# A change to a kernel

A Trainium2 kernel in raw Bass. Each change is traced through the code before it is run; then its result is given, and at the end why.

## The inputs

From the reference program:

~~~python
kernel_name = 'mk_perceiver_d1_seqx_r4_8ff76c'
~~~

The reference program's inputs, by name, type and shape:

~~~text
x: float32 [128, 32, 256]
ctx_768: float32 [128, 257, 192]
L0_xattn_Wq: float32 [256, 256]
L0_xattn_bq: float32 [256]
L0_xattn_Wkv: float32 [512, 192]
L0_xattn_bkv: float32 [512]
L0_xattn_Wo: float32 [256, 256]
L0_xattn_bo: float32 [256]
L0_attn_in_gamma: float32 [256]
L0_attn_gate_W: float32 [8, 48, 32]
L0_attn_cand_W: float32 [8, 48, 32]
L0_attn_out_W: float32 [8, 32, 48]
L0_attn_gate_beta_raw: float32 [8, 48]
L0_attn_gate_theta: float32 [8, 48]
L0_attn_cand_beta_raw: float32 [8, 48]
L0_attn_cand_theta: float32 [8, 48]
L0_attn_ff_gamma: float32 [256]
L0_attn_ffg_W: float32 [682, 256]
L0_attn_ffu_W: float32 [682, 256]
L0_attn_ffd_W: float32 [256, 682]
L0_ffn_router_w: float32 [256, 8]
L0_ffn_router_b: float32 [8]
L0_ffn_w1: float32 [8, 256, 2048]
L0_ffn_w2: float32 [8, 1024, 256]
~~~

## The kernel

This version passes the check below. Parts that the changes do not touch are left out, as marked.

~~~python
from contextlib import ExitStack
import numpy as np
import concourse.bass as bass
from concourse import mybir
F32 = mybir.dt.float32
F32R = mybir.dt.float32r
I32 = mybir.dt.int32
U32 = mybir.dt.uint32
ALU = mybir.AluOpType
ACT = mybir.ActivationFunctionType
AXX = mybir.AxisListType.X
P = 128
B, L, D = 128, 32, 256
# ... lines 14 to 18 left out
GB = P // L
NG = B // GB
SPLIT = ((0, 0), (0, 1), (1, 0))
EPS = 1e-5
NE = 8
FI = D * 4 * 2 // 3
# ... lines 25 to 30 stand in the diff
HB, HI = 32, 48
RMS_MIN = 1e-12
ROUND = 1.5 * 2 ** 23
def at_least(eng, sem, value):
    if isinstance(value, int) and value <= 0:
        return
    eng.wait_ge(sem, value)
# ... lines 38 to 42 left out
class Plan:
    def __init__(self, nc, base, end):
        self.nc, self.at, self.end = nc, base, end
    def tensor(self, name, shape, dtype=F32):
        size = int(np.prod(shape[1:])) * 4
        self.at = (self.at + 31) // 32 * 32
        t = self.nc.alloc_sbuf_tensor_at(name, list(shape), dtype, offset=self.at)
        self.at += size
        assert self.at <= self.end, (name, self.at, self.end)
        return t
def build(nc, T, out):
    ctx = ExitStack()
    with ctx:
        def sem(name):
            return ctx.enter_context(nc.semaphore(name))
        x1_scr = nc.dram_tensor("x1_scr", (B * L, D), F32, kind="Internal").ap()
        vlast_scr = nc.dram_tensor("vlast_scr", (B, D), F32, kind="Internal").ap()
        base, end = nc.sbuf_base, nc.sbuf_usable_end
        keep = Plan(nc, base, end)
        ident = keep.tensor("ident", [P, P])
# ... lines 63 to 73 stand in the diff
        fu = top.tensor("fu", [P, 2, FI])
        fd = top.tensor("fd", [P, NF, D])
        rw = top.tensor("rw", [P, 2, NE])
        rb = top.tensor("rb", [P, NE])
        braw = top.tensor("braw", [P, 6])
        thr = top.tensor("thr", [P, 6])
        beta = top.tensor("beta", [P, 6])
        nthr = top.tensor("nthr", [P, 6])
        ebase = top.tensor("ebase", [P, 6])
        gam = [top.tensor(f"gam{i}", [P, 2]) for i in range(2)]
        gam1 = [top.tensor(f"gam1{i}", [P, 2]) for i in range(2)]
        moe_end = top.at
        first = Plan(nc, top.at, end)
        raw = top.tensor("raw", [P, WE])
# ... lines 88 to 90 left out
        cxl = first.tensor("cxl", [CK, 2, B])
        bvl = first.tensor("bvl", [P, D])
        vlast = first.tensor("vlast", [P, D])
        att = Plan(nc, keep.at, top_at)
# ... lines 95 to 124 left out
        on = [att.tensor(f"on{i}", [P, GB, 64]) for i in range(2)]
# ... lines 126 to 136 left out
        d_const = sem("d_const")
        d_cx = [sem(f"d_cx{i}") for i in range(2)]
        d_vb = [sem(f"d_vb{i}") for i in range(2)]
        d_xin = [sem(f"d_xin{i}") for i in range(2)]
        d_xres = [sem(f"d_xres{i}") for i in range(2)]
        d_x1 = [sem(f"d_x1{i}") for i in range(2)]
        d_vlast = sem("d_vlast")
        vl_mm, kv_mm, s_mm, pT_mm, o_mm = (sem(n) for n in ("vl_mm", "kv_mm", "s_mm", "pT_mm", "o_mm"))
        xT_mm, q_mm, oT_mm, out_mm = (sem(n) for n in ("xT_mm", "q_mm", "oT_mm", "out_mm"))
        k_ev, p_ex, pT0_ev = (sem(n) for n in ("k_ev", "p_ex", "pT0_ev"))
        xT_ev, q_ev, oT_ev = (sem(n) for n in ("xT_ev", "q_ev", "oT_ev"))
        vl_ev, mx, v_ev, pT1_ev, o_ev, rinv_ok, xsum_ok = (
            sem(n) for n in ("vl_ev", "mx", "v_ev", "pT1_ev", "o_ev", "rinv_ok", "xsum_ok"))
        st_ok, mv_ok, xn_ok = (sem(n) for n in ("st_ok", "mv_ok", "xn_ok"))
        pad_ok, wh_ok, wl_ok, ch_ok, cl_ok, kl_ok, ql_ok = (
            sem(n) for n in ("pad_ok", "wh_ok", "wl_ok", "ch_ok", "cl_ok", "kl_ok", "ql_ok"))
        c_ok, qbd_ok, ol_ok, on_ok, x1o_ok, var_ok, rstd_ok = (
            sem(n) for n in ("c_ok", "qbd_ok", "ol_ok", "on_ok", "x1o_ok", "var_ok", "rstd_ok"))
        consts = [(cxl, "cxl"), (wvl, "wvl"), (ident, "ident"), (wk, "wk"), (wv, "wv"), (wq, "wq"),
# ... lines 156 to 168 stand in the diff
                slot(k * 2 + 1, 1, False, False)
                slot(k * 2 + 2, 0, False, False)
            slot(NG - 1, (NG - 1) % 2, False, True)
        wsplit = Plan(nc, keep.at, end).tensor("wsplit", [P, 2, 2, WE], F32R)
        ff = Plan(nc, keep.at, keep.at + 2 * WE * 4)
        def ff_parts(name, shape):
            return [ff.tensor(f"{name}_{c}", shape, F32R) for c in ("hi", "lo")]
        fg_s, fu_s = ff_parts("fg_s", [P, 2, FI]), ff_parts("fu_s", [P, 2, FI])
        fnT = [ff_parts(f"fnT{i}", [P, 2, 2, P]) for i in range(2)]
        ff = Plan(nc, keep.at + 2 * WE * 4, top_at)
        gw = [ff.tensor(f"gw{i}", [P, 4, P]) for i in range(2)]
        ow = ff.tensor("ow", [P, 3, D])
        xr = ff.tensor("xr", [P, 2, D])
# ... lines 182 to 191 left out
        fT = ff.tensor("fT", [P, NF, 2, P])
        xmt = ff.tensor("xmt", [P, 2, D])
        xmT = ff.tensor("xmT", [P, 2, 2, P])
        st = {c: [ff.tensor(f"st{c}{i}", [P, 6]) for i in range(2)] for c in "AB"}
        mv2 = {c: ff.tensor(f"mv2{c}", [P, 2, 2]) for c in "AB"}
        small = {n: ff.tensor(n, [P, 2]) for n in
                 ("veA", "rsA", "veB", "rsB", "ssA", "smA", "spA", "scA", "ssB", "smB", "spB", "scB")}
# ... lines 199 to 204 stand in the diff
        lmax, lsum, maxp, best, posf = (moe.tensor(n, [P, NT]) for n in ("lmax", "lsum", "maxp", "best", "posf"))
        lsh, lex, oneh, rank, tot, cum, exc = (moe.tensor(n, [P, NT * NE]) for n in (
            "lsh", "lex", "oneh", "rank", "tot", "cum", "exc"))
        cnt, tlf, tiles, ctile, base_e, shift = (moe.tensor(n, [P, NE]) for n in (
            "cnt", "tlf", "tiles", "ctile", "base_e", "shift"))
        pos = moe.tensor("pos", [P, NT], I32)
        cmp7, alt7 = (moe.tensor(n, [P, NS, NE - 1]) for n in ("cmp7", "alt7"))
        expf, parf = (moe.tensor(n, [P, NS]) for n in ("expf", "parf"))
# ... lines 213 to 228 stand in the diff
        d_zero, d_mc, d_w = sem("d_zero"), sem("d_mc"), sem("d_w")
        z_ok, w_ready, d_sort = sem("z_ok"), sem("w_ready"), sem("d_sort")
        w0_ok, d_we = sem("w0_ok"), [sem(f"d_we{i}") for i in range(WP)]
# ... lines 232 to 244 stand in the diff
            step(0, 0, True, False)
            with eng.Fori(0, (NS - 3) // 2) as k:
                step(k * 2 + 1, 1, False, False)
                step(k * 2 + 2, 0, False, False)
            step(NS - 2, (NS - 2) % 2, False, False)
            step(NS - 1, (NS - 1) % 2, False, True)
# ... lines 251 to 255 left out
        d_ff, d_x, d_vec = sem("d_ff"), sem("d_x"), sem("d_vec")
        c2, be_ok, eb_ok, ez_ok, h0_ok = (sem(n) for n in ("c2", "be_ok", "eb_ok", "ez_ok", "h0_ok"))
        fh_ok, fl_ok, fnl_ok, w0l_ok = (sem(n) for n in ("fh_ok", "fl_ok", "fnl_ok", "w0l_ok"))
        stA_ok, mvA_ok, veA_ok, rsA_ok, xl_ok, ssA_ok, smA_ok, spA_ok, scA_ok, xr_ok = (sem(n) for n in (
            "stA_ok", "mvA_ok", "veA_ok", "rsA_ok", "xl_ok", "ssA_ok", "smA_ok", "spA_ok", "scA_ok", "xr_ok"))
        xrT_mm, xrT_ev, gc_mm, gc_ev, pot_ok, rnd_ok, spk_ok, mem_ok = (sem(n) for n in (
            "xrT_mm", "xrT_ev", "gc_mm", "gc_ev", "pot_ok", "rnd_ok", "spk_ok", "mem_ok"))
        zw_ok, zc_ok, h_ok, gru_mm, xa_ok, add_ok = (sem(n) for n in (
            "zw_ok", "zc_ok", "h_ok", "gru_mm", "xa_ok", "add_ok"))
        ssB_ok, smB_ok, spB_ok, scB_ok, fn_ok, fnT_mm, fnT_ev = (sem(n) for n in (
            "ssB_ok", "smB_ok", "spB_ok", "scB_ok", "fn_ok", "fnT_mm", "fnT_ev"))
        gu_mm, silu_ok, prod_ok, fd_mm, x2_ok = (sem(n) for n in ("gu_mm", "silu_ok", "prod_ok", "fd_mm", "x2_ok"))
        stB_ok, mvB_ok, veB_ok, rsB_ok, xm_ok, xmT_mm, xmT_ev, rt_mm, rt_ok = (sem(n) for n in (
            "stB_ok", "mvB_ok", "veB_ok", "rsB_ok", "xm_ok", "xmT_mm", "xmT_ev", "rt_mm", "rt_ok"))
        dv_chain = sem("dv_chain")
        xm_kept = sem("xm_kept")
# ... lines 272 to 277 left out
        NQ = NT // 2
# ... lines 279 to 292 left out
        def _(sp):
            def ln_row(g):
                return T["x"][bass.ds(g * P, P), :]
            def load_cx(g, s):
                sp.dma_start(cx[s][:, :, :, :], T["cx"][:, bass.ds(g * GB, GB), :, :]).then_inc(d_cx[s], 16)
# ... lines 298 to 303 left out
            def zero_rows(g):
                sp.dma_start(xs_scr[bass.ds(g * XROWS, XROWS), :].rearrange("(p s) d -> p s d", s=2),
                             xm[0:XROWS // 2, 0:2, :]).then_inc(d_zero, 16)
# ... lines 307 to 340 left out
            def store_x1(g, s):
                sp.wait_ge(x1o_ok, g + 1)
                sp.dma_start(x1_scr[bass.ds(g * P, P), :], x1o[s][:, :]).then_inc(d_x1[s], 16)
                zero_rows(g)
            def load_x1(g0, g1, stored):
# ... lines 346 to 348 left out
                sp.dma_start(xall[rows, :, :], x1_scr.rearrange("(b t) d -> b t d", b=B)[rows, :, :]).then_inc(d_x, 16)
# ... lines 350 to 375 left out
            for t, name in moec:
                load(t, name, d_mc)
            for t, name in moer:
                sp.dma_start(t[:, :], T[name].partition_broadcast(P)).then_inc(d_mc, 16)
            sp.wait_ge(w0l_ok, 1)
            for c in range(WP):
# ... lines 382 to 402 stand in the diff
                if half == 0:
                    pe.wait_ge(cl_ok, b + 1)
                    at_least(pe, kl_ok, 2 * b)
                else:
# ... lines 407 to 520 left out
            pe.wait_ge(on_ok, B)
# ... lines 522 to 537 left out
            def unit_out(Q):
                pe.wait_ge(h_ok, Q * 2 + 2)
# ... lines 540 to 544 left out
            def route(Q):
                pe.wait_ge(xmT_ev, Q + 1)
# ... lines 547 to 562 left out
            def down(q):
                pe.wait_ge(prod_ok, NF * q + NF - 1)
                at_least(pe, x2_ok, q)
                for i in range(2):
                    for f in range(NF):
                        if i == 0 and f == NF - 1:
                            pe.wait_ge(prod_ok, NF * q + NF)
# ... lines 570 to 572 left out
            def turn(q, par, parts):
                f, o, n, r = (c in parts for c in "fonr")
                if n:
                    pe.wait_ge(xr_ok, q * 2 + 6)
# ... lines 577 to 592 left out
                if r:
# ... lines 594 to 596 left out
                    else:
                        pe.wait_ge(fnl_ok, min(q + 1, NQ))
# ... lines 599 to 604 left out
                if r:
                    if o:
                        pe.wait_ge(xa_ok, q + 2)
# ... lines 608 to 627 left out
            pe.matmul(bank[4][:, 0:NT * NE], lt[:, :], oneh[:, :], start=True, stop=True)
            pe.matmul(bank[5][:, 0:NT * NE], ones[:, :], oneh[:, :], start=True, stop=True).then_inc(rank_mm, 1)
            pe.wait_ge(tab_ok, 3)
            def xs_transpose(sl, i):
                pe.wait_ge(d_xs[i], (sl - i) * 8 + 16)
                at_least(pe, xsTl_ok, sl)
                for k in range(2):
                    ins = pe.transpose(xs_bank[:, k * P:k * P + P], xs[i][:, k * P:k * P + P], ident[:, :])
                ins.then_inc(xsT_mm, 1)
            def hidden(sl, i, half, par):
                at_least(pe, hid_ok, 2 * sl + half - 1)
                for b_, o in ((a_bank, 0), (g_bank, FF)):
                    for n, (x, w) in enumerate(SPLIT):
                        for k in range(2):
                            c = k * 2 * FF + o + half * 512
                            ins = pe.matmul(b_[half][:, :], xsT[i][x][:, k, :],
                                            wsplit[:, bass.ds(par, 1), w, c:c + 512],
                                            start=(n + k == 0), stop=(n + k == 3))
                ins.then_inc(ag_mm, 1)
            def hid_transpose(sl, half):
                pe.wait_ge(hid_ok, 2 * sl + half + 1)
                at_least(pe, hTl_ok, 2 * sl + half - 1)
                for f in range(4):
# ... lines 651 to 657 stand in the diff
                        c = 4 * FF + f * D
                        ins = pe.matmul(y_bank[:, 0:D], hidT[f // 4][x][:, f % 4, :],
                                        wsplit[:, bass.ds(par, 1), w, c:c + D],
                                        start=(n == 0 and f == 0), stop=(n == 2 and f == FT - 1))
                ins.then_inc(y_mm, 1)
            def parity(sl):
                return pe.value_load(pari[0:1, bass.ds(sl, 1)], min_val=0, max_val=1)
            pe.sem_inc(y_mm, 1)
            xs_transpose(0, 0)
            def estep(sl, i, first, last):
                e = pe.value_load(expi[0:1, bass.ds(sl, 1)], min_val=0, max_val=NE - 1)
# ... lines 669 to 681 left out
            hid_transpose(NS - 1, 1)
            expert_down(NS - 1, parity(NS - 1))
        @block.scalar
        def _(act):
# ... lines 686 to 757 left out
            def square_sum(c, i, dst, src, need, Q, free, taken, done):
                alone(act, (need, Q * 2 + i + 1 if c == "A" else Q + 1), (free, Q), (taken, Q))
                act.activation(dst[:, i, :], src, ACT.Square,
                               accum_out=small["ss" + c][:, i:i + 1]).then_inc(done, 1)
            def scaled(dst, i, src, col, need, Q, done):
                alone(act, (need, Q + 1))
                act.activation(dst[:, i, :], src, ACT.Identity, scale=col[:, i:i + 1]).then_inc(done, 1)
            def gamma_copy(dst, g, mm, Q, done):
                act.wait_ge(mm, Q + 1)
# ... lines 767 to 770 left out
            def silu(q, f):
                act.wait_ge(gu_mm, NF * q + f + 1)
# ... lines 773 to 781 left out
            def route_copy(Q):
                act.wait_ge(xmT_mm, Q + 1)
                at_least(act, rt_mm, Q)
                act.activation(xmT[:, :, :, :], t_bank[:, :].rearrange("p (k i b) -> p k i b", k=2, i=2),
                               ACT.Identity).then_inc(xmT_ev, 1)
            def turn(q, par, parts):
                f, o, n, m, r = (c in parts for c in "fonmr")
                if n:
                    at_least(act, gc_mm, q * 2 + 4)
                    gamma_copy(xrT, 0, xrT_mm, q + 2, xrT_ev)
# ... lines 792 to 797 left out
                if o:
                    for i in range(2):
                        square_sum("B", i, fn, xa[:, i, :], xa_ok, q + 1, smB_ok, fnT_mm, ssB_ok)
# ... lines 801 to 804 left out
                if o:
                    for i in range(2):
                        scaled(fn, i, xa[:, i, :], small["scB"], scB_ok, q + 1, fn_ok)
                if n:
# ... lines 809 to 815 stand in the diff
                    at_least(act, gu_mm, NF * q)
                    gamma_copy(fnT[1 - par][0], 1, fnT_mm, q + 1, fnT_ev)
                if f:
                    silu(q, 4)
# ... lines 820 to 826 stand in the diff
            turns(act, turn)
            act.wait_ge(lsh_ok, 1)
            act.activation(lex[:, :], lsh[:, :], ACT.Exp).then_inc(lex_ok, 1)
            act.wait_ge(d_w, 16 * WP)
            act.wait_ge(fd_mm, NQ)
# ... lines 832 to 840 left out
            def silu_half(sl, half):
                act.wait_ge(ag_mm, 2 * sl + half + 1)
                at_least(act, hid_ok, 2 * sl + half - 1)
                act.activation(sa[half][:, :], a_bank[half][:, :], ACT.Silu).then_inc(sa_ok, 1)
            def hT_high(sl, half):
                act.wait_ge(hT_mm, 2 * sl + half + 1)
                act.wait_ge(y_mm, sl + 1)
                act.activation(hidT[half][0][:, :, :], hT_bank[half][:, :].rearrange("p (f b) -> p f b", f=4),
                               ACT.Identity).then_inc(hT_ev, 1)
            def xs_high(sl, i):
                act.wait_ge(xsT_mm, sl + 1)
                at_least(act, ag_mm, 2 * (sl - 1))
                act.activation(xsT[i][0][:, :, :], xs_bank[:, 0:2 * P].rearrange("p (k b) -> p k b", k=2),
                               ACT.Identity).then_inc(xsT_ev, 1)
# ... lines 855 to 858 left out
        def _(dve):
# ... lines 860 to 867 left out
            def norm_apply(g, s):
                dve.wait_ge(rstd_ok, g + 1)
                at_least(dve, xT_mm, g - 1)
                dve.tensor_scalar(xn[s][:, :], x_in[s][:, :], mv[s][:, 0:1], rstd[s][:, 0:1],
                                  ALU.subtract, ALU.mult).then_inc(xn_ok, 1)
            def v_copy(b, bs):
                dve.wait_ge(kv_mm, 3 * b + 3)
                dve.tensor_tensor(v[bs][:, :, :], kv_bank[(3 * bs) % 2][:, :].rearrange("p (t n) -> p t n", t=2),
                                  spread(bv[:, :], 1, 2), ALU.add).then_inc(v_ev, 1)
            def k_low(b, bs, half):
                dve.wait_ge(k_ev, 2 * b + half + 1)
                dve.scalar_tensor_tensor(kT[bs][1][:, half, :], kv_bank[((3 * bs) % 2 + half) % 2][:, 0:MP],
                                         bk[:, half:half + 1], kT[bs][0][:, half, :].bitcast(F32),
                                         ALU.add, ALU.subtract).then_inc(kl_ok, 1)
            def q_low(g, s):
                dve.wait_ge(q_ev, g + 1)
                for half in range(2):
                    ins = dve.scalar_tensor_tensor(qT[s][1][:, half, :], x_bank[:, half * P:half * P + P],
# ... lines 886 to 888 left out
            def take_out(b, bs):
# ... lines 890 to 894 left out
                for j in range(4):
                    q = slice(32 * j, 32 * j + 32)
                    ins = dve.tensor_tensor(
# ... lines 898 to 900 left out
            def out_sum(g, s):
# ... lines 902 to 904 left out
                dve.tensor_tensor(xsum[s][:, :], x_bank[:, 0:D], x_res[s][:, :], ALU.add).then_inc(xsum_ok, 1)
# ... lines 906 to 911 left out
            dve.tensor_tensor(vlast[:, :], x_bank[:, 0:D], bvl[:, :], ALU.add).then_inc(vl_ev, 1)
# ... lines 913 to 966 left out
            def stats_of(c, i, src, Q, st_ok_, mv_ok_, rs_ok_, used):
# ... lines 968 to 970 left out
                dve.bn_aggr(mv2[c][:, i, :], st[c][i][:, :]).then_inc(mv_ok_, 1)
            def potential(t, i):
                dve.wait_ge(gc_ev, t + 1)
                at_least(dve, mem_ok, t)
                for m in range(6):
                    ins = dve.scalar_tensor_tensor(mem[:, m, :], mem[:, m, :], beta[:, m:m + 1], gc[i][:, m, :],
                                                   ALU.mult, ALU.add)
# ... lines 978 to 980 left out
                dve.tensor_scalar(spk[i][:, :, :], mem[:, :, :], ROUND, ROUND, ALU.add, ALU.subtract).then_inc(rnd_ok, 1)
# ... lines 982 to 984 left out
            def membrane(t, i):
                dve.wait_ge(spk_ok, t + 1)
                for m in range(6):
                    ins = dve.scalar_tensor_tensor(mem[:, m, :], spk[i][:, m, :], nthr[:, m:m + 1], mem[:, m, :],
                                                   ALU.mult, ALU.add)
                ins.then_inc(mem_ok, 1)
            def fn_low(Q, buf):
                dve.wait_ge(fnT_ev, Q + 1)
                for k in range(2):
                    ins = dve.scalar_tensor_tensor(
                        buf[1][:, k, :, :], t_bank[:, 2 * k * P:2 * (k + 1) * P].rearrange("p (i b) -> p i b", i=2),
                        gam1[1][:, k:k + 1], buf[0][:, k, :, :].bitcast(F32), ALU.mult, ALU.subtract)
                ins.then_inc(fnl_ok, 1)
            def prod(q, f):
                dve.wait_ge(silu_ok, NF * q + f + 1)
                dve.tensor_tensor(fT[0:FW[f], f, :, :].rearrange("p i b -> p (i b)"), gu_bank[f % 3][0:FW[f], 2 * P:4 * P],
                                  sg[f % 2][0:FW[f], :], ALU.mult).then_inc(prod_ok, 1)
            def unit_sum(Q):
                dve.wait_ge(gru_mm, Q + 1)
                dve.wait_ge(xl_ok, Q * 2 + 2)
# ... lines 1005 to 1011 stand in the diff
                                  spread(rb[:, :], 1, 2), ALU.add).then_inc(rt_ok, 1)
            def turn(q, par, parts):
                f, o, n, m, r = (c in parts for c in "fonmr")
                last = q * 2 - 2
                if m:
                    for i in range(2):
                        stats_of("A", i, xall[:, q * 2 + 6 + i, :], q + 3, stA_ok, mvA_ok, rsA_ok, xl_ok)
                if r:
                    dve.wait_ge(fd_mm, q)
                    dve.wait_ge(add_ok, q)
                    dve.tensor_tensor(xall[:, bass.ds(last, 2), :], fd_bank[:, :].rearrange("p (i d) -> p i d", i=2),
                                      xall[:, bass.ds(last, 2), :], ALU.add).then_inc(x2_ok, 1)
                    alone(dve, (x2_ok, q))
                    for i in range(2):
                        stats_of("B", i, xall[:, last + i, :], q - 1, stB_ok, mvB_ok, rsB_ok, xm_ok)
                if f:
                    prod(q, 0)
                if r:
                    for i in range(2):
                        dve.wait_ge(rsB_ok, q)
                        at_least(dve, xmT_mm, q - 1)
                        at_least(dve, xm_kept, q - 1)
                        dve.tensor_scalar(xmt[:, i, :], xall[:, last + i, :], mv2["B"][:, i, 0:1],
                                          small["rsB"][:, i:i + 1], ALU.subtract, ALU.mult).then_inc(xm_ok, 1)
# ... lines 1036 to 1038 left out
                    unit_sum(q + 1)
                if f:
                    prod(q, 1)
                if n:
                    spikes(q * 2 + 4, 0)
# ... lines 1044 to 1050 stand in the diff
                if f:
                    prod(q, 2)
                if n:
                    potential(q * 2 + 5, 1)
                if f:
# ... lines 1056 to 1074 left out
            def te_bank(b_):
                return b_[:, 0:NT * NE].rearrange("p (t e) -> p t e", e=NE)
            def one_col(n):
                return ones[:, 0:1].to_broadcast([P, n])
            def then(ins):
                done[0] += 1
                ins.then_inc(dv_chain, 1)
                dve.wait_ge(dv_chain, done[0])
            te = lambda a: a[:, :].rearrange("p (t e) -> p t e", e=NE)
            et = lambda a: a[:, :].rearrange("p (e t) -> p e t", e=NE)
# ... lines 1085 to 1090 stand in the diff
            then(dve.tensor_scalar(rank[:, :], lsh[:, :], 0.0, None, ALU.is_ge))
            then(dve.tensor_tensor(te(cum), te(rank), spread(descend[:, :], 1, NT), ALU.mult))
            then(dve.tensor_reduce(best[:, :], te(cum), AXX, ALU.max))
            dve.tensor_tensor(te(oneh), te(cum), spread(best[:, :], 2, NE), ALU.is_equal).then_inc(oneh_ok, 1)
            dve.wait_ge(lex_ok, 1)
            then(dve.tensor_reduce(lsum[:, :], te(lex), AXX, ALU.add))
            then(dve.reciprocal(maxp[:, :], lsum[:, :]))
            dve.wait_ge(rank_mm, 1)
            then(dve.tensor_copy(et(tot), te_bank(bank[5]).rearrange("p t e -> p e t")))
            then(dve.tensor_tensor_scan(cum[:, :], one_col(NT * NE), tot[:, :], 0.0, ALU.mult, ALU.add))
            then(dve.tensor_tensor(exc[:, :], cum[:, :], tot[:, :], ALU.subtract))
# ... lines 1102 to 1107 stand in the diff
            then(dve.tensor_tensor(et(exc), et(exc), spread(shift[:, :], 2, NT), ALU.add))
# ... lines 1109 to 1114 stand in the diff
            then(dve.tensor_reduce(expf[:, :], cmp7[:, :, :], AXX, ALU.add))
            then(dve.tensor_reduce(parf[:, :], alt7[:, :, :], AXX, ALU.add))
            dve.tensor_copy(expi[:, :], expf[:, :]).then_inc(tab_ok, 1)
            dve.tensor_copy(pari[:, :], parf[:, :]).then_inc(tab_ok, 1)
            dve.tensor_copy(endi[:, :], ctile[:, :]).then_inc(tab_ok, 1)
            dve.wait_ge(w0_ok, 1)
            dve.tensor_tensor(wsplit[:, 0, 1, :], raw[:, :], wsplit[:, 0, 0, :].bitcast(F32), ALU.subtract).then_inc(w0l_ok, 1)
            def vstep(sl, i, first, last):
                vhid(sl, 0)
                if not first:
                    hT_low(sl - 1, 1)
                vhid(sl, 1)
                if not last:
# ... lines 1128 to 1133 stand in the diff
                at_least(dve, hT_mm, 2 * sl + half - 1)
                dve.tensor_tensor(hid[half][:, :], g_bank[half][:, :], sa[half][:, :], ALU.mult).then_inc(hid_ok, 1)
            def hT_low(sl, half):
                dve.wait_ge(hT_ev, 2 * sl + half + 1)
                dve.tensor_tensor(hidT[half][1][:, :, :], hT_bank[half][:, :].rearrange("p (f b) -> p f b", f=4),
                                  hidT[half][0][:, :, :].bitcast(F32), ALU.subtract).then_inc(hTl_ok, 1)
            def xs_low(sl, i):
                dve.wait_ge(xsT_ev, sl + 1)
                dve.tensor_tensor(xsT[i][1][:, :, :], xs_bank[:, 0:2 * P].rearrange("p (k b) -> p k b", k=2),
# ... lines 1143 to 1158 stand in the diff
            pool.memset(xm[:, 0:2, :], 0.0).then_inc(z_ok, 1)
            pool.memset(zero[:, :], 0.0).then_inc(c_ok, 1)
            pool.wait_ge(c_ok, 2)
            pool.wait_ge(d_const, CONST)
            def norm_scale(g, s):
                alone(pool, (mv_ok, g + 1), (xn_ok, g - 1))
                pool.tensor_scalar(vare[s][:, :], mv[s][:, 1:2], EPS, None, ALU.add).then_inc(var_ok, 1)
# ... lines 1166 to 1171 left out
            def block_queries(b, g, s, u, bs):
# ... lines 1173 to 1175 left out
                for x in range(2):
                    for half in range(2):
                        ins = pool.tensor_tensor(
                            qbd[bs][x][:, half, :].rearrange("p (j l) -> p j l", j=4),
                            spread(qT[s][x][:, half, u * L:u * L + L].bitcast(F32), 1, 4),
                            spread(headmask[:, :], 2, L), ALU.mult)
                ins.then_inc(qbd_ok, 1)
            def last_key(b, g, s, u, bs):
# ... lines 1184 to 1187 left out
                pool.tensor_tensor(olast[bs][:, :, :], vb[s][:, u, :].rearrange("p (g d) -> p g d", g=4),
                                   prob[bs][:, :, KEYS:M].to_broadcast([P, 4, DH]), ALU.mult).then_inc(ol_ok, 1)
            def normalise(b, g, s, u, bs):
# ... lines 1191 to 1193 left out
                pool.tensor_tensor(on[s][:, u, :].rearrange("p (g d) -> p g d", g=4), oraw[bs][:, :, :],
                                   spread(rinv[bs][:, :], 2, DH), ALU.mult).then_inc(on_ok, 1)
            def add_bias(g, s):
                pool.wait_ge(xsum_ok, g + 1)
                at_least(pool, d_x1[s], (g - s) * 8)
                pool.tensor_tensor(x1o[s][:, :], xsum[s][:, :], bo[:, :], ALU.add).then_inc(x1o_ok, 1)
            for i in range(2):
                for x in range(2):
                    pool.tensor_tensor(cx_s[i][x][:, :, M:MP], spread(zero[0:CK, :], 1, 2), spread(zero[0:CK, :], 1, 2),
                                       ALU.add).then_inc(pad_ok, 1)
# ... lines 1204 to 1208 left out
            pool.memset(ebase[:, :], float(np.e)).then_inc(eb_ok, 1)
            pool.wait_ge(d_vec, 16 * len(vectors))
            pool.wait_ge(eb_ok, 1)
            pool.tensor_scalar(braw[:, :], braw[:, :], -1.0, None, ALU.mult).then_inc(ez_ok, 1)
# ... lines 1213 to 1215 left out
            pool.tensor_scalar(beta[:, :], beta[:, :], 1.0, None, ALU.add).then_inc(be_ok, 1)
            for i in range(2):
                pool.tensor_scalar(gam1[i][:, :], gam[i][:, :], 1.0, None, ALU.add).then_inc(be_ok, 1)
            pool.tensor_scalar(nthr[:, :], thr[:, :], -1.0, None, ALU.mult).then_inc(be_ok, 1)
# ... lines 1220 to 1253 left out
            def std_inverse(c, Q, mv_ok_, ve_ok, rs_ok, used):
                alone(pool, (mv_ok_, Q * 2 + 2), (used, Q * 2))
                pool.tensor_scalar(small["ve" + c][:, :], mv2[c][:, :, 1], EPS, None, ALU.add).then_inc(ve_ok, 1)
                pool.wait_ge(ve_ok, Q + 1)
                pool.tensor_tensor(small["rs" + c][:, :], small["ve" + c][:, :], halfneg[:, :].to_broadcast([P, 2]),
                                   ALU.pow).then_inc(rs_ok, 1)
            def rms_scale(c, Q, ss_ok, sm_ok, sp_ok, sc_ok, used):
# ... lines 1261 to 1263 left out
                pool.wait_ge(sm_ok, Q + 1)
                pool.tensor_tensor(small["sp" + c][:, :], small["sm" + c][:, :], halfneg[:, :].to_broadcast([P, 2]),
                                   ALU.pow).then_inc(sp_ok, 1)
                alone(pool, (sp_ok, Q + 1), (used, Q * 2))
                pool.tensor_scalar(small["sc" + c][:, :], small["sp" + c][:, :], float(D) ** 0.5, None,
                                   ALU.mult).then_inc(sc_ok, 1)
            def state(Q, i):
                t = Q * 2 + i
                alone(pool, (spk_ok, t + 1), (h_ok, t))
                pool.tensor_scalar(zed[:, :, :], spk[i][:, 0:3, :], 0.5, 0.5, ALU.mult, ALU.add)
                pool.tensor_scalar(wed[:, :, :], spk[i][:, 0:3, :], -0.5, 0.5, ALU.mult, ALU.add).then_inc(zw_ok, 1)
                pool.wait_ge(zw_ok, t + 1)
                pool.tensor_tensor(zed[:, :, :], zed[:, :, :], spk[i][:, 3:6, :], ALU.mult)
                pool.tensor_tensor(wed[:, :, :], wed[:, :, :], hT[1 - i][:, :, :], ALU.mult).then_inc(zc_ok, 1)
                pool.wait_ge(zc_ok, t + 1)
                at_least(pool, gru_mm, Q)
                pool.tensor_tensor(hT[i][:, :, :], wed[:, :, :], zed[:, :, :], ALU.add).then_inc(h_ok, 1)
            def turn(q, par, parts):
                f, o, n, m, r = (c in parts for c in "fonmr")
                if r:
                    std_inverse("B", q - 1, mvB_ok, veB_ok, rsB_ok, xm_ok)
                if m:
                    std_inverse("A", q + 3, mvA_ok, veA_ok, rsA_ok, xl_ok)
                if o:
                    rms_scale("B", q + 1, ssB_ok, smB_ok, spB_ok, scB_ok, fn_ok)
                    pool.wait_ge(xa_ok, q + 2)
                    pool.tensor_tensor(xall[:, bass.ds(q * 2 + 2, 2), :], xall[:, bass.ds(q * 2 + 2, 2), :], xa[:, :, :],
# ... lines 1291 to 1297 stand in the diff
                    rms_scale("A", q + 3, ssA_ok, smA_ok, spA_ok, scA_ok, xr_ok)
                if n:
                    state(q + 2, 1)
            turns(pool, turn)
# ... lines 1302 to 1304 left out
            for t in range(NT):
                if t == 0:
                    pool.wait_ge(pos_ok, 1)
                pool.indirect_dma_start(xs_scr, bass.IndirectOffsetOnAxis(pos[:, t:t + 1].bitcast(U32), 0),
                                        xm[:, t, :], None).then_inc(d_sort, 16)
            pool.wait_ge(w0l_ok, 1)
            pool.sem_inc(w_ready, 1)
            pool.wait_ge(d_w, 32 * WP)
            pool.wait_ge(tab_ok, 3)
            for e in range(1, NE):
                if e > 1:
                    last_slot = pool.value_load(endi[0:1, e - 2:e - 1], min_val=0, max_val=NS)
                    pool.wait_ge(y_mm, last_slot + 1)
                for c in range(WP):
# ... lines 1319 to 1322 left out
                    pool.tensor_tensor(high, raw[:, PIECES[c]], zero[:, :].to_broadcast([P, WE // WP]),
                                       ALU.add).then_inc(whi_ok, 1)
                    pool.wait_ge(whi_ok, n + 1)
                    pool.tensor_tensor(low, raw[:, PIECES[c]], high.bitcast(F32), ALU.subtract).then_inc(wlo_ok, 1)
                    pool.wait_ge(wlo_ok, n + 1)
# ... lines 1328 to 1339 stand in the diff
    bkv = i["L0_xattn_bkv"].reshape(NH, 2, DH)
    ctxT = i["ctx_768"].transpose(2, 0, 1).reshape(2, CK, B, M)
    wv = wkv[:, 1].transpose(2, 0, 1)
    bv = bkv[:, 1]
    def rows(w):
        return f(w.reshape(2, w.shape[0] // 2, w.shape[1]).transpose(1, 0, 2))
    def by_head(a):
        return a.reshape(*a.shape[:-2], 4, 4, DH).swapaxes(-3, -2)
    T = {
        "x": f(i["x"].reshape(B * L, D)),
        "cx": f(ctxT.transpose(1, 2, 0, 3)),
        "cxl": f(ctxT[:, :, :, KEYS].transpose(1, 0, 2)),
        "wk": rows(wkv[:, 0].transpose(2, 0, 1).reshape(C, D)),
        "wv": rows(wv.reshape(C, D)),
        "wvl": rows(by_head(wv).reshape(C, D)),
        "wq": rows(i["L0_xattn_Wq"].T),
        "wo": f(i["L0_xattn_Wo"].T.reshape(4, 2, 2, DH, D).transpose(1, 0, 3, 2, 4).reshape(P, 2, D)),
        "bk": f(bkv[:, 0].reshape(2, P).T),
        "bq": f(i["L0_xattn_bq"].reshape(2, P).T),
        "bv": f(bv.reshape(D)),
        "bvl": f(by_head(bv).reshape(D)),
        "bo": f(i["L0_xattn_bo"]),
        "ident": np.eye(P, dtype=np.float32),
        "headmask": (DH ** -0.5 * (np.arange(P)[:, None] // DH % 4 == np.arange(4)[None, :])).astype(np.float32),
    }
    def block_diagonal(w):
        h, o, n = w.shape
        m = np.zeros((h, n, h, o), w.dtype)
        m[np.arange(h), :, np.arange(h), :] = w.transpose(0, 2, 1)
        return m.reshape(h * n, h * o)
    def drive(w):
        m = block_diagonal(w).reshape(2, P, 3, P)
        return f(np.stack([m[0, :, 0], m[0, :, 1], m[1, :, 1], m[1, :, 2]], 1))
    def columns(a):
        return f(a.reshape(-1, P).T)
    fd = np.zeros((NF * P, D), np.float32)
    fd[:FI] = i["L0_attn_ffd_W"].T
    T |= {
        "gw": drive(i["L0_attn_gate_W"]),
        "cw": drive(i["L0_attn_cand_W"]),
        "ow": f(block_diagonal(i["L0_attn_out_W"]).reshape(3, P, D).transpose(1, 0, 2)),
        "braw": f(np.concatenate([columns(i["L0_attn_gate_beta_raw"]), columns(i["L0_attn_cand_beta_raw"])], 1)),
        "thr": f(np.concatenate([columns(i["L0_attn_gate_theta"]), columns(i["L0_attn_cand_theta"])], 1)),
# ... lines 1383 to 1386 left out
        "fd": f(fd.reshape(NF, P, D).transpose(1, 0, 2)),
        "rw": rows(i["L0_ffn_router_w"]),
        "rb": f(i["L0_ffn_router_b"]),
        "we": f(np.concatenate([
# ... lines 1391 to 1396 stand in the diff
    }
    return T
def kernel(**inputs):
    import concourse.bacc as bacc
    from concourse.bass_utils import run_bass_kernel_spmd
    arrays = lay_out({name: np.asarray(a) for name, a in inputs.items()})
    nc = bacc.Bacc("TRN2", target_bir_lowering=False, num_devices=1)
    T = {name: nc.dram_tensor(name, a.shape, mybir.dt.from_np(a.dtype), kind="ExternalInput").ap()
         for name, a in arrays.items()}
    out = nc.dram_tensor("out", (B * L, D), F32, kind="ExternalOutput").ap()
    build(nc, T, out)
    results = run_bass_kernel_spmd(nc, [arrays], core_ids=[0])
    return results.results[0]["out"].reshape(B, L, D)
~~~

## The check

Each version is built for the chip and then run in the instruction-level simulator with its race detector on. The run must end, and the outputs must be finite and agree with the reference within bounds. A version can fail by a data race, a semaphore race, a deadlock, NaN or inf, wrong values, a read of memory that it has not written, or a refusal by the build. The simulator fills memory that was never written with NaN and refuses most reads of bytes that still belong to an earlier tile. The race detector takes semaphore waits and drains, with what follows from them, as order. Queue order serves between TensorE's matmuls and transposes, except in the row-tile case below; on another engine it does not order a compute instruction's write after an earlier compute instruction's read, whatever the distance. It also counts as data races, when nothing orders them, two engines on one PSUM bank and 32-partition quadrant, reads included; two matmuls from different row tiles of one tiling mode into one bank and quadrant; and two Pool instructions in which different Q7 cores both read or both write the same 16 partitions, the cores being counted from each operand's start partition. A wait on an engine's compute instruction covers its earlier compute instructions. Most reads of SBUF or PSUM bytes last written under another tensor's name are refused, padding included.

## Change 1, to the kernel above

~~~diff
--- before.py
+++ after.py
@@ -25,6 +25,7 @@
 FF = 1024
 FT = FF // P
 WE = 2 * 2 * FF + FT * D
+DX = D + 2
 WP = 3
 NS = B * L // P + NE - 1
 NF = (FI + P - 1) // P
@@ -63,11 +64,11 @@
         halfneg = keep.tensor("halfneg", [P, 1])
         zero = keep.tensor("zero", [P, 1])
         NT = L
-        top = Plan(nc, end - 4 * (2 * NT * D + NT * NE + 4 * FI + NF * D + 3 * NE + WE) - 96 - 9 * 32, end)
+        top = Plan(nc, end - 4 * (NT * D + NT * DX + NT * NE + 4 * FI + NF * D + 3 * NE + WE) - 96 - 9 * 32, end)
         top_at = top.at
         xall = top.tensor("xall", [P, NT, D])
         xm_at = top.at
-        xm = top.tensor("xm", [P, NT, D])
+        xm = top.tensor("xm", [P, NT, DX])
         logit = top.tensor("logit", [P, NT, NE])
         moe_at = top.at
         fg = top.tensor("fg", [P, 2, FI])
@@ -156,13 +157,11 @@
                   (bk, "bk"), (bq, "bq"), (headmask, "headmask"), (wo, "wo")]
         rows = [(bv, "bv"), (bvl, "bvl"), (bo, "bo")]
         CONST = 16 * (len(consts) + len(rows))
-        passed = {}
+        passed = sem("passed")
         def alone(eng, *waits):
             for s_, v in waits:
                 at_least(eng, s_, v)
-            if eng not in passed:
-                passed[eng] = sem(f"passed{len(passed)}")
-            eng.sem_inc(passed[eng], 1)
+            eng.sem_inc(passed, 1)
         def slots(eng, slot):
             slot(0, 0, True, False)
             with eng.Fori(0, NG // 2 - 1) as k:
@@ -199,6 +198,7 @@
         moe = Plan(nc, moe_at, moe_end)
         lt = moe.tensor("lt", [P, P])
         ones = moe.tensor("ones", [P, P])
+        token = moe.tensor("token", [P, NT])
         descend = moe.tensor("descend", [P, NE])
         slotno = moe.tensor("slotno", [P, NS])
         altern = moe.tensor("altern", [P, NE])
@@ -213,16 +213,17 @@
         expi, pari = (moe.tensor(n, [P, NS], I32) for n in ("expi", "pari"))
         endi = moe.tensor("endi", [P, NE], I32)
         assert moe.at <= end
-        moe = Plan(nc, xm_at, xm_at + NT * D * 4)
-        xs = [moe.tensor(f"xs{i}", [P, D]) for i in range(2)]
+        moe = Plan(nc, xm_at, xm_at + NT * DX * 4)
+        xs = [moe.tensor(f"xs{i}", [P, DX]) for i in range(2)]
         xsT = [[moe.tensor(f"xsT{i}{c}", [P, 2, P], F32R) for c in ("hi", "lo")] for i in range(2)]
         sa = [moe.tensor(f"sa{i}", [P, 512]) for i in range(2)]
         hid = [moe.tensor(f"hid{i}", [P, 512]) for i in range(2)]
         hidT = [[moe.tensor(f"hidT{i}{c}", [P, 4, P], F32R) for c in ("hi", "lo")] for i in range(2)]
-        ys = [moe.tensor(f"ys{i}", [P, D]) for i in range(2)]
-        yg = [moe.tensor(f"yg{i}", [P, D]) for i in range(4)]
-        xs_scr = nc.dram_tensor("xs_scr", (NS * P, D), F32, kind="Internal").ap()
-        ys_scr = nc.dram_tensor("ys_scr", (NS * P, D), F32, kind="Internal").ap()
+        aux = [moe.tensor(f"aux{i}", [P, 2]) for i in range(2)]
+        ys = [moe.tensor(f"ys{i}", [P, D + 1]) for i in range(2)]
+        yr = [moe.tensor(f"yr{i}", [P, D + 1]) for i in range(4)]
+        xs_scr = nc.dram_tensor("xs_scr", (NS * P, DX), F32, kind="Internal").ap()
+        ys_scr = nc.dram_tensor("ys_scr", (NS * P, D + 1), F32, kind="Internal").ap()
         a_bank, g_bank = bank[0:2], bank[2:4]
         hT_bank = bank[4:6]
         xs_bank, y_bank = bank[6], bank[7]
@@ -232,13 +233,13 @@
         whi_ok, wlo_ok, xsTl_ok, hTl_ok = (sem(n) for n in ("whi_ok", "wlo_ok", "xsTl_ok", "hTl_ok"))
         PIECES = [slice(c * WE // WP, (c + 1) * WE // WP) for c in range(WP)]
         d_xs, d_ys = [sem(f"d_xs{i}") for i in range(2)], [sem(f"d_ys{i}") for i in range(2)]
-        d_yg = [sem(f"d_yg{i}") for i in range(4)]
+        d_yr = [sem(f"d_yr{i}") for i in range(4)]
         route_ok, lsh_ok, lex_ok, oneh_ok, rank_mm, pos_ok, tab_ok = (sem(n) for n in (
             "route_ok", "lsh_ok", "lex_ok", "oneh_ok", "rank_mm", "pos_ok", "tab_ok"))
-        xsT_mm, xsT_ev, ag_mm, sa_ok, hid_ok, hT_mm, hT_ev, y_mm, y_ok, fin_ok = (sem(n) for n in (
-            "xsT_mm", "xsT_ev", "ag_mm", "sa_ok", "hid_ok", "hT_mm", "hT_ev", "y_mm", "y_ok", "fin_ok"))
-        d_out = sem("d_out")
-        moec = [(lt, "lt")]
+        xsT_mm, xsT_ev, ag_mm, sa_ok, hid_ok, hT_mm, hT_ev, y_mm, y_ok, aux_ok = (sem(n) for n in (
+            "xsT_mm", "xsT_ev", "ag_mm", "sa_ok", "hid_ok", "hT_mm", "hT_ev", "y_mm", "y_ok", "aux_ok"))
+        d_out, d_add = sem("d_out"), [sem(f"d_add{i}") for i in range(4)]
+        moec = [(lt, "lt"), (token, "token")]
         moer = [(descend, "descend"), (slotno, "slotno"), (altern, "altern")]
         MOEC = 16 * (len(moec) + len(moer))
         def tiles_of_experts(eng, step):
@@ -382,21 +383,20 @@
                 sp.dma_start(raw[:, PIECES[c]], T["we"][1, :, PIECES[c]]).then_inc(d_w, 16)
             def load_xs(sl, i):
                 sp.dma_start(xs[i][:, :], xs_scr[bass.ds(sl * P, P), :]).then_inc(d_xs[i], 16)
+            sp.wait_ge(x2_ok, NQ)
+            sp.dma_start(out.rearrange("(b t) d -> b t d", b=B), xall[:, :, :]).then_inc(d_out, 16)
             sp.wait_ge(d_sort, 16 * NT)
             load_xs(0, 0)
             load_xs(1, 1)
             def sstep(sl, i, first, last):
                 if not (isinstance(sl, int) and sl + 2 >= NS):
                     sp.wait_ge(xsT_mm, sl + 1)
+                    sp.wait_ge(aux_ok, sl + 1)
                     load_xs(sl + 2, i)
-                sp.wait_ge(y_ok, sl + 1)
+                sp.wait_ge(y_ok, 2 * sl + 2)
                 sp.dma_start(ys_scr[bass.ds(sl * P, P), :], ys[i][:, :]).then_inc(d_ys[i], 16)
             tiles_of_experts(sp, sstep)
-            for c in range(4):
-                sp.wait_ge(fin_ok, 8 * (c + 1))
-                sp.dma_start(out.rearrange("(b t) d -> b t d", b=B)[:, 8 * c:8 * c + 8, :],
-                             xall[:, 8 * c:8 * c + 8, :]).then_inc(d_out, 16)
-            sp.wait_ge(d_out, 64)
+            sp.wait_ge(d_out, 16)
         @block.tensor
         def _(pe):
             def k_half(b, bs, half):
@@ -651,7 +651,7 @@
                     ins = pe.transpose(hT_bank[half][:, f * P:f * P + P], hid[half][:, f * P:f * P + P], ident[:, :])
                 ins.then_inc(hT_mm, 1)
             def expert_down(sl, par):
-                at_least(pe, y_ok, sl)
+                at_least(pe, y_ok, 2 * sl)
                 pe.wait_ge(hTl_ok, 2 * sl + 2)
                 for n, (x, w) in enumerate(SPLIT):
                     for f in range(FT):
@@ -809,7 +809,7 @@
                     drive_copy(q * 2 + 5, 1)
                 if m:
                     for i in range(2):
-                        square_sum("A", i, xr, xm[:, q * 2 + 6 + i, :], xl_ok, q + 3, smA_ok, xrT_mm, ssA_ok)
+                        square_sum("A", i, xr, xm[:, q * 2 + 6 + i, 0:D], xl_ok, q + 3, smA_ok, xrT_mm, ssA_ok)
                 if f:
                     silu(q, 3)
                 if o:
@@ -820,7 +820,7 @@
                     silu(q, 5)
                 if m:
                     for i in range(2):
-                        scaled(xr, i, xm[:, q * 2 + 6 + i, :], small["scA"], scA_ok, q + 3, xr_ok)
+                        scaled(xr, i, xm[:, q * 2 + 6 + i, 0:D], small["scA"], scA_ok, q + 3, xr_ok)
                 if parts == "m":
                     for w, w_s in ((fg, fg_s), (fu, fu_s)):
                         act.activation(w_s[0][:, :, :], w[:, :, :], ACT.Identity).then_inc(fh_ok, 1)
@@ -1005,7 +1005,7 @@
                 at_least(dve, add_ok, Q)
                 at_least(dve, fn_ok, Q * 2)
                 dve.tensor_tensor(xa[:, :, :], r_bank[:, :].rearrange("p (i d) -> p i d", i=2),
-                                  xm[:, bass.ds(Q * 2, 2), :], ALU.add).then_inc(xa_ok, 1)
+                                  xm[:, bass.ds(Q * 2, 2), 0:D], ALU.add).then_inc(xa_ok, 1)
             def logits_out(Q):
                 dve.wait_ge(rt_mm, Q + 1)
                 dve.tensor_tensor(logit[:, bass.ds(Q * 2, 2), :], r_bank[:, 0:2 * NE].rearrange("p (i e) -> p i e", i=2),
@@ -1044,7 +1044,7 @@
                 if m:
                     for i in range(2):
                         dve.wait_ge(rsA_ok, q + 4)
-                        dve.tensor_scalar(xm[:, q * 2 + 6 + i, :], xall[:, q * 2 + 6 + i, :], mv2["A"][:, i, 0:1],
+                        dve.tensor_scalar(xm[:, q * 2 + 6 + i, 0:D], xall[:, q * 2 + 6 + i, :], mv2["A"][:, i, 0:1],
                                           small["rsA"][:, i:i + 1], ALU.subtract, ALU.mult).then_inc(xl_ok, 1)
                 if n:
                     membrane(q * 2 + 4, 0)
@@ -1085,6 +1085,7 @@
             dve.wait_ge(d_mc, MOEC)
             dve.wait_ge(route_ok, 1)
             dve.wait_ge(rt_ok, NQ)
+            dve.wait_ge(xm_kept, NQ)
             then(dve.tensor_reduce(lmax[:, :], logit[:, :, :], AXX, ALU.max))
             dve.tensor_tensor(te(lsh), logit[:, :, :], spread(lmax[:, :], 2, NE), ALU.subtract).then_inc(lsh_ok, 1)
             dve.wait_ge(lsh_ok, 1)
@@ -1102,6 +1103,7 @@
             then(dve.tensor_reduce(cnt[:, :], et(tot), AXX, ALU.add))
             then(dve.tensor_scalar(tlf[:, :], cnt[:, :], 1.0 / P, (P - 1) / P - 0.5 + 0.5 / P, ALU.mult, ALU.add))
             then(dve.tensor_scalar(tiles[:, :], tlf[:, :], ROUND, ROUND, ALU.add, ALU.subtract))
+            then(dve.tensor_scalar(tiles[:, :], tiles[:, :], 1.0, None, ALU.max))
             then(dve.tensor_tensor_scan(ctile[:, :], one_col(NE), tiles[:, :], 0.0, ALU.mult, ALU.add))
             then(dve.tensor_tensor(base_e[:, :], ctile[:, :], tiles[:, :], ALU.subtract))
             then(dve.scalar_tensor_tensor(shift[:, :], base_e[:, :], float(P), et(exc)[:, :, 0], ALU.mult, ALU.subtract))
@@ -1109,6 +1111,8 @@
             then(dve.tensor_tensor(te(rank), te_bank(bank[4]), et(exc).rearrange("p e t -> p t e"), ALU.add))
             then(dve.tensor_tensor(rank[:, :], rank[:, :], oneh[:, :], ALU.mult))
             then(dve.tensor_reduce(posf[:, :], te(rank), AXX, ALU.add))
+            then(dve.tensor_copy(xm[:, :, D], maxp[:, :]))
+            then(dve.tensor_copy(xm[:, :, D + 1], token[:, :]))
             dve.tensor_copy(pos[:, :], posf[:, :]).then_inc(pos_ok, 1)
             then(dve.tensor_tensor(cmp7[:, :, :], spread(slotno[:, :], 2, NE - 1), spread(ctile[:, 0:NE - 1], 1, NS), ALU.is_ge))
             then(dve.tensor_tensor(alt7[:, :, :], cmp7[:, :, :], spread(altern[:, 0:NE - 1], 1, NS), ALU.mult))
@@ -1128,6 +1132,8 @@
                     xs_low(sl + 1, 1 - i)
                 if not first:
                     y_copy(sl - 1, 1 - i)
+                if not last:
+                    aux_copy(sl + 1, 1 - i)
                 hT_low(sl, 0)
             def vhid(sl, half):
                 dve.wait_ge(sa_ok, 2 * sl + half + 1)
@@ -1143,16 +1149,20 @@
                                   xsT[i][0][:, :, :].bitcast(F32), ALU.subtract).then_inc(xsTl_ok, 1)
             def y_copy(sl, i):
                 dve.wait_ge(y_mm, sl + 2)
+                dve.wait_ge(aux_ok, sl + 1)
                 at_least(dve, d_ys[i], (sl - i) * 8)
-                dve.tensor_copy(ys[i][:, :], y_bank[:, 0:D]).then_inc(y_ok, 1)
+                dve.tensor_scalar(ys[i][:, 0:D], y_bank[:, 0:D], aux[i][:, 0:1], None, ALU.mult).then_inc(y_ok, 1)
+                dve.tensor_scalar(ys[i][:, D:D + 1].bitcast(I32), aux[i][:, 1:2], -1.0, float(B * L),
+                                  ALU.mult, ALU.add).then_inc(y_ok, 1)
+            def aux_copy(sl, i):
+                at_least(dve, y_ok, 2 * (sl - 1))
+                dve.wait_ge(xsT_mm, sl + 1)
+                dve.tensor_copy(aux[i][:, :], xs[i][:, D:DX]).then_inc(aux_ok, 1)
             xs_low(0, 0)
+            aux_copy(0, 0)
             tiles_of_experts(dve, vstep)
             hT_low(NS - 1, 1)
             y_copy(NS - 1, (NS - 1) % 2)
-            for t in range(NT):
-                dve.wait_ge(d_yg[t % 4], 16 * (t // 4 + 1))
-                dve.scalar_tensor_tensor(xall[:, t, :], yg[t % 4][:, :], maxp[:, t:t + 1], xall[:, t, :],
-                                         ALU.mult, ALU.add).then_inc(fin_ok, 1)
         @block.gpsimd
         def _(pool):
             pool.memset(halfneg[:, :], -0.5).then_inc(c_ok, 1)
@@ -1291,7 +1301,7 @@
                                        ALU.add).then_inc(add_ok, 1)
                 if r:
                     pool.wait_ge(xm_ok, q * 2)
-                    pool.tensor_copy(xm[:, bass.ds(q * 2 - 2, 2), :], xmt[:, :, :]).then_inc(xm_kept, 1)
+                    pool.tensor_copy(xm[:, bass.ds(q * 2 - 2, 2), 0:D], xmt[:, :, :]).then_inc(xm_kept, 1)
                 if n:
                     state(q + 2, 0)
                 if m:
@@ -1328,12 +1338,22 @@
                     if e + 1 < NE:
                         load_w(e + 1, c)
                 pool.sem_inc(w_ready, 1)
-            pool.wait_ge(d_ys[0], 16 * ((NS + 1) // 2))
-            pool.wait_ge(d_ys[1], 16 * (NS // 2))
-            for t in range(NT):
-                at_least(pool, fin_ok, t - 3)
-                pool.indirect_dma_start(yg[t % 4][:, :], None, ys_scr,
-                                        bass.IndirectOffsetOnAxis(pos[:, t:t + 1].bitcast(U32), 0)).then_inc(d_yg[t % 4], 16)
+            pool.wait_ge(d_out, 16)
+            def load_ys(sl):
+                pool.wait_ge(d_ys[sl % 2], 16 * (sl // 2 + 1))
+                at_least(pool, d_add[sl % 4], 16 * (sl // 4))
+                pool.dma_start(yr[sl % 4][:, :], ys_scr[sl * P:(sl + 1) * P, :]).then_inc(d_yr[sl % 4], 16)
+            for sl in range(2):
+                load_ys(sl)
+            for sl in range(NS):
+                if sl + 2 < NS:
+                    load_ys(sl + 2)
+                pool.wait_ge(d_yr[sl % 4], 16 * (sl // 4 + 1))
+                pool.indirect_dma_start(out, bass.IndirectOffsetOnAxis(yr[sl % 4][:, D:D + 1].bitcast(U32), 0),
+                                        yr[sl % 4][:, 0:D], None, bounds_check=B * L - 1, oob_is_err=False,
+                                        compute_op=ALU.add).then_inc(d_add[sl % 4], 16)
+            for i in range(4):
+                pool.wait_ge(d_add[i], 16 * ((NS + 3 - i) // 4))
 def lay_out(i):
     f = lambda a: np.ascontiguousarray(a)
     wkv = i["L0_xattn_Wkv"].reshape(NH, 2, DH, C)
@@ -1391,6 +1411,7 @@
             i["L0_ffn_w1"].reshape(NE, 2, P, 2 * FF).transpose(0, 2, 1, 3).reshape(NE, P, 4 * FF),
             i["L0_ffn_w2"].reshape(NE, FT, P, D).transpose(0, 2, 1, 3).reshape(NE, P, FT * D)], 2)),
         "lt": np.triu(np.ones((P, P), np.float32), 1),
+        "token": (B * L - np.arange(B * L)).astype(np.float32).reshape(B, L),
         "descend": np.arange(NE, 0, -1).astype(np.float32),
         "slotno": np.arange(NS).astype(np.float32),
         "altern": np.where(np.arange(NE) % 2, -1.0, 1.0).astype(np.float32),
~~~

### Trace

1. Hunks in order.
 - `DX = D + 2`, so `xm` is [P, 32, 258] and the `top` formula follows.
 - `passed` becomes one semaphore.
 - `token` joins the `moe` plan.
 - `xs` gets 258 columns, `aux` is new, `ys`/`yr` get 257, `xs_scr` 258, `ys_scr` 257.
 - `d_yr`, `aux_ok`, `d_add[4]` appear; `fin_ok` goes.
 - SP stores `xall` to `out` early, and waits on `aux_ok` and `y_ok` 2*sl+2.
 - PE waits `y_ok` 2*sl.
 - ACT, DVE and Pool uses of `xm` become `0:D`.
 - DVE waits `xm_kept`, clamps `tiles`, writes `xm` columns D and D+1, scales in `y_copy`, and gains `aux_copy`; its final combine loop goes.
 - Pool loads `yr` and scatter-adds into `out`.
 - Host adds `token`.

2. Space. `xm` grows by 32*2*4 = 256 bytes to 33024, a multiple of 32, and the `top` formula adds the same 256, so tensors after it keep their alignment. The overlay at `xm_at` takes xs 2*1056, xsT 4*1024, sa 4096, hid 4096, hidT 8192, aux 64, ys and yr 6*1056 = 6336: 28992 of 33024 bytes. `token` adds 128 bytes to the table plan. The `att` and `ff` plans end at `top_at`, now 256 bytes lower; parts of both are left out, so their totals cannot be formed.

3. `passed`. Can `eng.sem_inc(passed, 1)` from several engines make a semaphore race? Here a race needs a wait that those increments could meet. `alone` only increments it; no printed line waits on it. The waits inside `alone` are on other semaphores, each on the engine itself, so their order is unchanged.

4. Zeroing. `pool.memset(xm[:, 0:2, :], 0.0)` covers all 258 columns, and `zero_rows` sends `xm[0:XROWS // 2, 0:2, :]` into `xs_scr` rows of 258. Padding rows therefore hold probability 0 and token 0. Could the new DVE writes to columns D, D+1 meet those zeroing reads? DVE already overwrote `xm[:, 0:2, 0:D]`, from the same source rows, much earlier in the second phase; the wait guarding that lies in left-out lines and would precede the new writes too. Pool's `xm_kept` copies touch only `0:D`, and DVE waits `xm_kept` NQ.

5. New columns. `then(dve.tensor_copy(xm[:, :, D], maxp[:, :]))` follows the waited reciprocal; `token` is loaded under `d_mc`, whose total `MOEC` is computed from `len(moec)`. Both copies pass through `dv_chain` before `pos_ok` is incremented, and Pool waits `pos_ok` 1 before the first sort DMA. Each sort DMA moves 258 floats to rows of 258, all written: columns 0:D by the kept copy, the other two here.

6. Clamp. `tiles = max(tiles, 1)` is in place at equal indices after a `then`. With k non-empty experts the sum is at most 32 + k - 1 + 8 - k = 39 = NS. `ctile` therefore stays within the slots and the table of 39 remains enough.

7. The early store. SP waits `x2_ok` NQ, incremented once per pair by the DVE add that last writes `xall`. The removed combine was the only later writer. `d_out` reaches 16, waited by SP at its end and by Pool before any add. SP already waited `w0l_ok`, which DVE posts after all turns, so the wait adds no cycle.

8. `aux_copy`. `aux_copy(0, 0)` waits `xsT_mm` 1; PE waited `d_xs[0]` 16 before that transpose, so `xs[0]` has landed. In `vstep(0)` `aux_copy(1, 1)` waits `y_ok` 0, skipped, and `xsT_mm` 2, already implied by `xs_low(1)`. In `vstep(5)` `y_copy(4, 0)` brings `y_ok` to 10, then `aux_copy(6, 0)` waits `2 * (6 - 1)` = 10, so both reads of `aux[0]` have finished. In `vstep(38)` `not last` skips it, leaving 39 increments. Does SP overwrite `xs` too soon? `sp.wait_ge(aux_ok, sl + 1)` precedes `load_xs(sl + 2, i)`, and `aux_copy(sl)` runs one vstep ahead.

9. `y_copy`. For sl = 4: `y_mm` 6 (one initial increment), `aux_ok` 5, `d_ys[0]` 32, meaning slots 0 and 2 are stored. Two instructions give `y_ok` 9 and 10; SP waits 10, PE before slot 5's down matmul waits `2 * 5` = 10. Bank 7 is thus never touched by both. Legality: the PSUM input with an SBUF [P,1] fp32 scalar is one tensor input; the second reads SBUF and writes int32 through a bitcast of equal width. Values: 4096 - token, exact below 2^24. Token is 4096 - row, so the row comes back; padding gives 4096.

10. Does DVE's program order hold a deadlock? `expert_down(sl)` needs `hTl_ok` 2*sl+2 and `y_ok` 2*sl. `y_copy(sl-1)` stands in `vstep(sl)` before `hT_low(sl, 0)`, as it did, and of PE needs only slot sl-1's matmul. SP's store waits on `y_ok`, and `d_ys` frees `ys` two slots later. The cycle does not close.

11. Pool tail. `load_ys(0)` waits `d_ys[0]` 16. DVE waits for each store before the same parity's next, so one increment at most is outstanding per semaphore. For sl = 4: `load_ys(6)` waits `d_add[2]` 16, which frees `yr[2]` from slot 2, then waits `d_yr[0]` 32 and scatters. Last loads: slot 38 into `yr[2]`, wait `d_add[2]` 144 (nine adds: 2 to 34), right. Final waits: i = 0,1,2 give 10 each and i = 3 gives 9; slots modulo 4 number 10, 10, 10, 9. Every add is awaited.

12. Are two adds in flight a data race? With two-slot lookahead, adds sl and sl-1 overlap in time. The Trainium skill's DMA page warns that an accumulate loses a write landing between its read and write of the same bytes, and that duplicate indices in one DMA keep one addend. Each token is sorted to one row, so real destination rows differ across all slots. Padding's 4096 exceeds `bounds_check=B * L - 1` with `oob_is_err=False`, so these repeated indices touch nothing. The sort scatters already run 32 unordered indirect writes on distinct rows of `xs_scr`. The accumulate, fp32 to fp32, is issued from GpSimd, which that page requires.

13. Values. `out` receives x2, then adds y times maxp for its token, the former combine. Padding rows give 0 times prob 0, finite and dropped. Unused slots are zero rows, since `zero_rows` covers all NS*P rows; their expert index is at most 7.

14. Weighing. No fault is found. The riskiest access is the accumulating scatter into `out`; `pool.wait_ge(d_out, 16)` closes it against the plain store, and unique tokens with the bounds check close it between slots. Left open are the 256 bytes taken from partly unseen plans and the detector's treatment of overlapping indirect adds. The forecast is a pass.

Verdict before the run: it passes the check (chance of passing: 75 in 100).

### Result

The version passed the check.

## Why change 1 passed

A near version failed with a semaphore race:

~~~text
SemaphoreRace: Pool (I-9125) waits for semaphore $191 d_add >= 16, which can be met by Pool (I-9116) (incremented it to 16) and also by Pool (I-9122) (incremented it to 32): on hardware the wait may pass after either.
~~~

From that version to this one:

~~~diff
--- before.py
+++ after.py
@@ -158,11 +158,9 @@
         rows = [(bv, "bv"), (bvl, "bvl"), (bo, "bo")]
         CONST = 16 * (len(consts) + len(rows))
-        passed = {}
+        passed = sem("passed")
         def alone(eng, *waits):
             for s_, v in waits:
                 at_least(eng, s_, v)
-            if eng not in passed:
-                passed[eng] = sem(f"passed{len(passed)}")
-            eng.sem_inc(passed[eng], 1)
+            eng.sem_inc(passed, 1)
         def slots(eng, slot):
             slot(0, 0, True, False)
@@ -241,5 +239,5 @@
         xsT_mm, xsT_ev, ag_mm, sa_ok, hid_ok, hT_mm, hT_ev, y_mm, y_ok, aux_ok = (sem(n) for n in (
             "xsT_mm", "xsT_ev", "ag_mm", "sa_ok", "hid_ok", "hT_mm", "hT_ev", "y_mm", "y_ok", "aux_ok"))
-        d_out, d_add = sem("d_out"), sem("d_add")
+        d_out, d_add = sem("d_out"), [sem(f"d_add{i}") for i in range(4)]
         moec = [(lt, "lt"), (token, "token")]
         moer = [(descend, "descend"), (slotno, "slotno"), (altern, "altern")]
@@ -1106,4 +1104,5 @@
             then(dve.tensor_scalar(tlf[:, :], cnt[:, :], 1.0 / P, (P - 1) / P - 0.5 + 0.5 / P, ALU.mult, ALU.add))
             then(dve.tensor_scalar(tiles[:, :], tlf[:, :], ROUND, ROUND, ALU.add, ALU.subtract))
+            then(dve.tensor_scalar(tiles[:, :], tiles[:, :], 1.0, None, ALU.max))
             then(dve.tensor_tensor_scan(ctile[:, :], one_col(NE), tiles[:, :], 0.0, ALU.mult, ALU.add))
             then(dve.tensor_tensor(base_e[:, :], ctile[:, :], tiles[:, :], ALU.subtract))
@@ -1343,5 +1342,5 @@
             def load_ys(sl):
                 pool.wait_ge(d_ys[sl % 2], 16 * (sl // 2 + 1))
-                at_least(pool, d_add, 16 * (sl - 3))
+                at_least(pool, d_add[sl % 4], 16 * (sl // 4))
                 pool.dma_start(yr[sl % 4][:, :], ys_scr[sl * P:(sl + 1) * P, :]).then_inc(d_yr[sl % 4], 16)
             for sl in range(2):
@@ -1353,6 +1352,7 @@
                 pool.indirect_dma_start(out, bass.IndirectOffsetOnAxis(yr[sl % 4][:, D:D + 1].bitcast(U32), 0),
                                         yr[sl % 4][:, 0:D], None, bounds_check=B * L - 1, oob_is_err=False,
-                                        compute_op=ALU.add).then_inc(d_add, 16)
-            pool.wait_ge(d_add, 16 * NS)
+                                        compute_op=ALU.add).then_inc(d_add[sl % 4], 16)
+            for i in range(4):
+                pool.wait_ge(d_add[i], 16 * ((NS + 3 - i) // 4))
 def lay_out(i):
     f = lambda a: np.ascontiguousarray(a)
~~~

The easiest place to break is the reuse of `yr` in the Pool tail. Before slot 4 is loaded into `yr[0]`, slot 0's scatter-add must have finished reading it, and slot 1's add may be in flight too.

The near version had one `d_add` and `at_least(pool, d_add, 16 * (sl - 3))`, which for `load_ys(4)` asks for 16. Adds 0 and 1 have both been issued, with no wait on add 0's completion between them. The message fits: I-9125 waits for 16, which I-9116 or I-9122 can meet. Likely these are `load_ys(4)`'s wait and adds 0 and 1.

Here `at_least(pool, d_add[sl % 4], 16 * (sl // 4))` asks `d_add[0]` for 16. Only add 0 has been issued on it; add 4 comes later in Pool's order. Each wait thus has a single possible source. For slot 38, `d_add[2]` must reach 144, from the nine adds 2 to 34. The closing loop waits for 10, 10, 10 and 9 adds.

The rule is the message's. The Trainium skill's DMA page says the same: one semaphore per in-flight slot, since increments of two DMAs can fill one count.

The `passed` and `tiles` hunks do not bear on that message.

The trace in hindsight. The forecast was right. Step 11 decided it: its `d_add` values recount correctly (16 for slot 6, 144 for slot 38, final counts 10, 10, 10, 9). Its remark on one outstanding increment concerns `d_ys`, though, and it never asks whether two adds in flight could meet one `d_add` wait, the fault of the near version. Step 14 put the main risk at the scatter into `out` instead, closed by `d_out` and the unique tokens. Steps 4 and 13 rest on left-out lines for the zeroing guard and for `zero_rows` covering every row; step 2 leaves the `att` and `ff` totals open. The pass settles the space doubt and the detector's view of overlapping indirect adds, for the checker only; the chip was not run.

To carry over. When a change adds DMAs that overlap in flight and wait on each other's completion, check for every wait which issued DMAs can raise that semaphore; give each in-flight buffer slot its own semaphore and recount its thresholds.
